# A change to a kernel

A Trainium2 kernel in raw Bass. Each change is traced through the code before it is run; then its result is given, and at the end why.

## The inputs

The reference program's inputs, by name, type and shape:

~~~text
L0_attn_hidden_states: float32 [1, 2048, 128]
L0_attn_Wq: float32 [128, 128]
L0_attn_Wk: float32 [128, 128]
L0_attn_Wv: float32 [128, 128]
L0_attn_Wg: float32 [128, 128]
L0_attn_Wo: float32 [128, 128]
L0_attn_lepe_w: float32 [128, 1, 5]
L0_attn_lepe_b: float32 [128]
L0_ffn_Wqkv: float32 [6, 128, 3072]
L0_ffn_q_scale: float32 [6, 64]
L0_ffn_k_scale: float32 [6, 64]
L0_ffn_Wo: float32 [6, 1024, 128]
L0_ffn_ln_g: float32 [6, 128]
L0_ffn_ln_b: float32 [6, 128]
L0_ffn_W1: float32 [6, 128, 682]
L0_ffn_b1: float32 [6, 682]
L0_ffn_W2: float32 [6, 341, 128]
L0_ffn_b2: float32 [6, 128]
~~~

## The kernel

This version passes the check below. Parts that the changes do not touch are left out, as marked.

~~~python
from contextlib import ExitStack
import concourse.bass as bass
import numpy as np
from concourse import mybir
F32 = mybir.dt.float32
F32R = mybir.dt.float32r
BF16 = mybir.dt.bfloat16
ALU = mybir.AluOpType
ACT = mybir.ActivationFunctionType
AX = mybir.AxisListType
P = 128
S = 2048
D = 128
T = 256
G = S // T
C = T // P
NCH = S // P
T1 = 512
G1 = S // T1
C1 = T1 // P
W = 32
NW = P // W
DEPTH = 6
N = DEPTH * G
H = 16
DH = 64
HALF = DH // 2
HQ = 4
HP = H // 2
INNER = H * DH
F = 341
FT = [(0, 128), (128, 128), (256, 85)]
KEYS = 2 * W
H1, DK = 8, 16
KLEPE = 5
NEG = -1e25
TINY = 1e-24
LN_EPS = 1e-5
QK_SCALE = 8.0
LG, LB, B1A, B1G, B2 = 0, 1, 2, 5, 8
VB, KB, QB = 0, 1, 2
HIGH = ("whv_done", "whk_done", "whq_done")
LOW = ("wlv_done", "wlk_done", "wlq_done")
PTB, WO, NORM, FF = 4, 5, 6, 7
SCHEDULE = """a_vs0 a_v0 a_vs1 b_lnq a_sqy0 a_sqx0 b_rcq a_v1 a_mx0 a_rot0 a_x0 a_my0 b_sub0 b_rq w_h1 b_scale0 a_sqy1
    b_max0 c_xs b_exp0 a_mx1 a_rot1 a_y0 c_xb b_nrm0 c_zsq a_sqx1 a_halo a_xs+1 a_my1 c_rs b_sum0 b_s0 b_scale1
    a_lnk b_rqt b_s1 a_sqy2 a_x1 b_pto0 b_sub1 c_zh a_rh a_y1 c_wo c_zl b_s2 c_mu b_s3 c_var a_norm0 a_x2 b_pto1
    a_rl a_rck a_y2 b_pt0 b_exp1 a_rot2 a_sqx2 b_max1 b_oto0 c_zn a_mx2 a_my2 b_sum1 c_gelu0 b_pt1 b_att0 b_nrm1
    b_att1 c_h0 w_l0 a_sp0 a_rot3 a_kn0 w_h0 a_xh+1 a_sp1 b_wo a_kn1 a_xl+1 a_x3 a_sqy3 b_pto2 a_y3 b_pt2 c_hm0
    c_h1 a_mx3 a_my3 w_l1 b_att2 c_hm1 c_gelu1 b_xb a_sqx3 b_pt3 c_h2 b_pto3 c_hm2 a_norm1 c_gelu2 b_att3 c_wh
    c_wl w_h2 c_fin c_down w_l2 b_oto1""".split()
LAG = {"w": 0, "a": 0, "b": 1, "c": 2}
def part(token):
    name, plus = (token[:-2], 1) if token.endswith("+1") else (token, 0)
    return name.rstrip("0123456789"), int(name[-1]) if name[-1].isdigit() else 0, LAG[token[0]] - plus
def run(parts, tail):
    for it in range(-1, N + 2):
        for name, i, lag in map(part, SCHEDULE):
            if name in parts and 0 <= it - lag < N:
                parts[name](it - lag, i)
        if it >= N:
            for g in range(G - 2) if it == N else (G - 2, G - 1):
                tail(g)
# ... lines 64 to 75 left out
    both = lambda a: np.concatenate([a, a], 1)
# ... lines 77 to 85 left out
    mask = np.where(np.stack([first, seen, np.roll(first, W, 0)], 1), 0.0, NEG)
    ind = np.zeros((P, W), f32)
    sel = np.zeros((P, HQ, P), f32)
# ... lines 89 to 102 left out
def program(nc, a):
    with ExitStack() as ctx:
        def sb(name, shape, dt=F32):
            return ctx.enter_context(nc.sbuf_tensor(name, shape, dt))
        def sem(name):
            return ctx.enter_context(nc.semaphore(name))
        ps = ctx.enter_context(nc.psum_tensor("ps", [P, 8, 512], F32))
        XA = sb("XA", [P, 1 + S])
        XB = sb("XB", [P, 1 + 2 * T])
        rope = sb("rope", [P, 2, 4, T])
        wh = sb("wh", [P, 3 * INNER], F32R)
        wl = sb("wl", [P, 3 * INNER], F32R)
        wo = sb("wo", [P, HP, D])
        w1h = sb("w1h", [P, 2 * F], F32R)
        w1l = sb("w1l", [P, 2 * F], F32R)
        w2 = sb("w2", [P, 3, D])
        veca = sb("veca", [P, 2, 4])
        vecc = sb("vecc", [P, 2, 9])
        Kt = sb("Kt", [P, 2, HQ, T])
        Kb = sb("Kb", [P, HP, T])
        Kh = sb("Kh", [P, HP, W])
        Qtb = sb("Qtb", [P, 2, 2, HQ, T])
        UV = sb("UV", [P, 2, 4, 2 * T])
        sq = sb("sq", [P, 2, 2, 2 * T])
        xs = sb("xs", [P, T])
        xh = sb("xh", [P, 2, T], F32R)
        xl = sb("xl", [P, 2, T], F32R)
        raw = sb("raw", [P, 3 * INNER])
        w1raw = sb("w1raw", [P, 2 * F])
        Vs = sb("Vs", [P, 2, C, 512])
        V2 = sb("V2", [P, 2, 4 * C, 512])
        E = sb("E", [P, C, HP, 2, KEYS])
        PT = sb("PT", [P, HP, P])
        OT = sb("OT", [P, C, HP, P])
        R = sb("R", [P, 2, T])
        Rh = sb("Rh", [P, T], F32R)
        Rl = sb("Rl", [P, T], F32R)
        rq = sb("rq", [P, C, HQ, HQ])
        mx = sb("mx", [P, C, H])
        rs = sb("rs", [P, C, H])
        ri = sb("ri", [P, C, H])
        zs = sb("zs", [P, T])
        zr = sb("zr", [P, T])
        zh = sb("zh", [P, T], F32R)
        zl = sb("zl", [P, T], F32R)
        hid = sb("hid", [P, 3, T])
        mask = sb("mask", [P, 3, KEYS], BF16)
        identb = sb("identb", [P, P], BF16)
        ident = sb("ident", [P, P])
        ind = sb("ind", [P, W])
        sel = sb("sel", [P, HQ, P], F32R)
        mean = sb("mean", [P, P])
        cen = sb("cen", [P, P])
        ln256 = sb("ln256", [P, 1])
        eps = sb("eps", [P, 1])
        zq = hid[:, 0, :]
        hf = D // 2
        V2flat = V2[:, :, :, :].rearrange("p a w n -> p (a w n)")
        xt = V2flat[:, 0:S].rearrange("p (c n) -> p c n", c=NCH)
        xn = V2flat[:, S:2 * S].rearrange("p (c n) -> p c n", c=NCH)
        vT = V2flat[:, 2 * S:3 * S + KLEPE - 1]
        xr = raw[:, 0:S].rearrange("p (c n) -> p c n", c=NCH)
        Qt = Qtb[:, 0, :, :, :]
        Qb = Qtb[:, 1, :, :, :].rearrange("p h j t -> p (h j) t")
        Qflat = Qtb[:, :, :, :, :].rearrange("p a h j t -> p (a h j t)")
        qT = Qflat[:, 0:S]
        wb = Qflat[:, S:S + 5 * P]
        kvs = Qflat[:, S + 5 * P:S + 6 * P]
        ksb = Qflat[:, S + 6 * P:S + 7 * P]
        blk = Qflat[:, S + 7 * P:S + 8 * P]
        lw = Qflat[:, S + 8 * P:S + 8 * P + KLEPE + 1]
        ksum = Qflat[:, S + 8 * P + 8:S + 8 * P + 9]
        vsum = Qflat[:, S + 8 * P + 9:S + 8 * P + 10]
        rope1 = rope[:, 0, :, :].rearrange("p i t -> p (i t)")[:, 0:NCH * 2 * DK].rearrange("p (c a n) -> p c a n", c=NCH, a=2)
        stats = E[:, 0, 0:4, :, :].rearrange("p j r n -> p (j r n)")[:, 0:6 * NCH].rearrange("p (c n) -> p c n", c=NCH)
        mv = E[:, 0, 4:8, :, :].rearrange("p j r n -> p (j r n)")[:, 0:2 * NCH].rearrange("p (c n) -> p c n", c=NCH)
        rstd1 = OT[:, 0, 0, 0:NCH]
        sqf = sq[:, :, :, :].rearrange("p a b n -> p (a b) n")
        Kst = Kt[:, :, :, :].rearrange("p h q t -> p (h q) t")
        SEMS = """const_in x_in b1_in scratch_out out_done
            bn_done mv_done rs1_done xn_done xT_done qkv1_done u1_done qk1_done v1_done kv_done kvs_done
            qT_done vTp_done vT_done f1_done cv_done o1_done y1_done x1_done memset_done pool_set sel_done
            tab_in w_in w1_in veca_in wo_in w2_in vecc_in whv_done whk_done whq_done wlv_done wlk_done wlq_done w1h_done w1l_done xa_done xs_done xh_done xl_done
            vproj_done vs_done v2_in v2_halo k_in q_in proj_done sq_done mul_done rot_done norm_done rc_done ln_done r_done
            rh_done rl_done rkb_done khat_done k_halo rqt_done rq_done s_done e_done m_done sub_done p_done rs_done
            ri_done pt_done pts_done pn_done o_done ots_done wo_done xb_done cb_done z_act mu_done
            zsq_done var_done zln_done rstd_done zn_done zb_done zh_done zl_done h_done gelu_done hm_done w2_done
            fin_done fin_sum""".split()
        s = {name: sem(name) for name in SEMS}
        block = ctx.enter_context(nc.Block())
        @block.sync
        def _(e):
# ... lines 195 to 203 left out
            def weights_a(l):
                if l:
                    for low in LOW:
                        e.wait_ge(s[low], l)
                    e.wait_ge(s["mul_done"], (l - 1) * G * 16)
                e.dma_start(raw[:, :], a["Wqkv"][l]).then_inc(s["w_in"], 16)
                e.dma_start(veca[:, l % 2, :], a["veca"][l]).then_inc(s["veca_in"], 16)
            def weights_b(l):
                if l:
                    e.wait_ge(s["wo_done"], l * G * C)
                e.dma_start(wo[:, :, :], a["Wo2"][l]).then_inc(s["wo_in"], 16)
            def weights_c(l):
                if l:
                    e.wait_ge(s["w1l_done"], l)
                    e.wait_ge(s["xa_done"], l * G)
                e.dma_start(w1raw[:, :], a["W1"][l]).then_inc(s["w1_in"], 16)
                e.dma_start(vecc[:, l % 2, :], a["vecc"][l]).then_inc(s["vecc_in"], 16)
            def weights_d(l):
                if l:
                    e.wait_ge(s["w2_done"], l * G)
                e.dma_start(w2[:, :, :], a["W2"][l]).then_inc(s["w2_in"], 16)
            def tables(m):
                if m:
                    e.wait_ge(s["tab_in"], m * 16)
                if m >= 2:
                    e.wait_ge(s["mul_done"], (m - 1) * 16)
                e.dma_start(rope[:, m % 2, :, :], a["c_rope"][m % G]).then_inc(s["tab_in"], 16)
            def windows(m):
# ... lines 232 to 236 left out
                for r in range(2):
# ... lines 238 to 240 left out
                    for w in range(NW - 1):
                        e.dma_start(V2[r * DH:r * DH + W, m % 2, C * w + C:C * w + 2 * C, :],
                                    Vs[w * W:(w + 1) * W, r, :, :]).then_inc(s["v2_in"], 16)
                    e.dma_start(V2[r * DH:r * DH + W, m % 2, 1, :], Vs[P - W:P, r, 0, :]).then_inc(s["v2_in"], 16)
            def halo(m):
                e.wait_ge(s["v2_in"], (m + 1) * 256)
                if m:
                    e.wait_ge(s["o_done"], (m - 1) * C + 1)
                for r in range(2):
                    e.dma_start(V2[r * DH:r * DH + W, 1 - m % 2, 0, :],
                                V2[r * DH + W:(r + 1) * DH, m % 2, 4 * C - 1, :]).then_inc(s["v2_halo"], 16)
            def keys(m):
                e.wait_ge(s["khat_done"], m * 2 + 2)
                e.wait_ge(s["k_halo"], m + 1)
                if m:
                    e.wait_ge(s["s_done"], m * C)
                for hq in range(HQ):
                    for half in range(2):
                        p0, j0 = hq // 2 * DH + half * W, hq % 2 * HQ
                        e.dma_start(Kb[p0:p0 + W, j0:j0 + HQ, :],
                                    Kt[hq * W:(hq + 1) * W, half, :, :]).then_inc(s["k_in"], 16)
            def queries(m):
                e.wait_ge(s["rot_done"], m * 8 + 8)
                if m:
                    e.wait_ge(s["s_done"], m * C)
                for hq in range(HQ):
                    for half in range(2):
                        p0, j0 = hq // 2 * DH + half * W, hq % 2 * HQ
                        e.dma_start(Qb[p0:p0 + W, j0:j0 + HQ, :],
                                    Qt[hq * W:(hq + 1) * W, half, :, :]).then_inc(s["q_in"], 16)
# ... lines 271 to 303 left out
        def _(e):
            def mm(out, lhsT, rhs, start=True, stop=True, **kw):
                return e.matmul(out, lhsT, rhs, start=start, stop=stop, **kw)
            def mm3(out, hi, lo, mh, ml, start=True, stop=True):
                mm(out, hi, mh, start, False)
                mm(out, lo, mh, False, False)
                return mm(out, hi, ml, False, stop)
            e.wait_ge(s["const_in"], 64)
            e.wait_ge(s["memset_done"], 6)
            for g in range(G1):
                for c in range(C1):
                    e.wait_ge(s["xn_done"], g * C1 + c + 1)
                    ins = e.transpose(ps[:, g, c * P:(c + 1) * P], xn[:, g * C1 + c, :], ident[:, :])
                ins.then_inc(s["xT_done"], 1)
            e.wait_ge(s["b1_in"], 16 * 8)
            def kv_sums(c):
                e.wait_ge(s["qk1_done"], c + 1)
                e.wait_ge(s["v1_done"], c + 1)
                b = c % 2
                k_t = UV[:, b, 1, P:2 * P]
                v_t = sqf[:, b, 0:P]
                mm(ps[:, 2, 0:P + 1], k_t, sqf[:, b, 0:P + 1], c == 0, c == NCH - 1)
                mm(ps[:, 3, 0:1], v_t, sqf[:, b, P:P + 1], c == 0, c == NCH - 1)
                if c >= 4 and c % 2 == 0:
                    e.wait_ge(s["qT_done"], c // 2 - 1)
                e.transpose(ps[:, 4 + (c // 2) % 2, (c % 2) * P:(c % 2 + 1) * P], UV[:, b, 1, 0:P],
                            ident[:, :]).then_inc(s["kv_done"], 1)
            e.wait_ge(s["xa_done"], G)
            for c in range(NCH):
# ... lines 333 to 335 left out
                mm(ps[:, c % 2, 0:2 * P], XA[:, 1 + c * P:1 + (c + 1) * P], wb[:, 0:2 * P])
                mm(ps[:, 6 + c % 2, 0:P], XA[:, 1 + c * P:1 + (c + 1) * P], wb[:, 2 * P:3 * P]).then_inc(s["qkv1_done"], 1)
                if c >= 1:
                    kv_sums(c - 1)
# ... lines 340 to 342 left out
            for g in range(G1):
                if g >= 2:
                    e.wait_ge(s["vT_done"], g - 1)
                mm(ps[:, g % 2, :], wb[:, 2 * P:3 * P], XA[:, 1 + g * T1:1 + (g + 1) * T1]).then_inc(s["vTp_done"], 1)
            e.wait_ge(s["kvs_done"], 4)
            e.wait_ge(s["qT_done"], NCH // 2)
            for g in range(G1):
                if g >= 1:
                    e.wait_ge(s["o1_done"], g)
                mm(ps[:, 4, :], wb[:, 3 * P:4 * P], XA[:, 1 + g * T1:1 + (g + 1) * T1])
                mm(ps[:, 5, :], kvs, qT[:, g * T1:(g + 1) * T1])
                mm(ps[:, 6, :], ksb, qT[:, g * T1:(g + 1) * T1]).then_inc(s["f1_done"], 1)
                e.wait_ge(s["o1_done"], g + 1)
                if g >= 1:
                    e.wait_ge(s["x1_done"], g)
                for c in range(C1):
                    ins = mm(ps[:, 7, c * P:(c + 1) * P], sqf[:, 3, c * P:(c + 1) * P], wb[:, 4 * P:5 * P])
                ins.then_inc(s["y1_done"], 1)
            e.wait_ge(s["x1_done"], G1)
            e.wait_ge(s["sel_done"], 4)
            def a_v(m, c):
                xs = slice(c * P, (c + 1) * P)
                if c == 0:
                    e.wait_ge(s["xl_done"], m + 1)
                if c == 0 and m % G == 0:
                    e.wait_ge(s["wlv_done"], m // G + 1)
                for r in range(2):
                    if c == 1:
                        e.wait_ge(s["vs_done"], m * 4 + r + 1)
                    elif m and r == 0:
                        e.wait_ge(s["sq_done"], m * 8)
                    elif m:
                        e.wait_ge(s["mul_done"], m * 16)
                    cols = slice(VB * INNER + r * 512, VB * INNER + (r + 1) * 512)
                    mm3(ps[:, r, :], xh[:, m % 2, xs], xl[:, m % 2, xs], wh[:, cols], wl[:, cols]).then_inc(s["vproj_done"], 1)
            def project(m, p, half):
                for i in range(2):
                    c0 = (KB if p < 2 else QB) * INNER + half * 512 + (2 * (p % 2) + i) * P
                    ins = mm3(ps[:, half, i * T:(i + 1) * T], wh[:, c0:c0 + P], wl[:, c0:c0 + P], xh[:, m % 2, :],
                              xl[:, m % 2, :])
                ins.then_inc(s["proj_done"], 1)
            def a_x(m, p):
                if p % 2 == 0 and m % G == 0:
                    e.wait_ge(s[LOW[KB + p // 2]], m // G + 1)
                if p == 0:
                    e.wait_ge(s["vs_done"], m * 4 + 3)
                elif p == 3:
                    e.wait_ge(s["khat_done"], m * 2 + 1)
                else:
                    e.wait_ge(s["sq_done"], m * 8 + 2 * p)
                project(m, p, 0)
            def a_y(m, p):
                if p == 0:
                    e.wait_ge(s["vs_done"], m * 4 + 4)
                elif p == 3:
                    e.wait_ge(s["khat_done"], m * 2 + 2)
                else:
                    e.wait_ge(s["mul_done"], m * 16 + 4 * p)
                project(m, p, 1)
            def a_norm(m, side):
                e.wait_ge(s["sq_done"], m * 8 + 4 * side + 4)
                if side:
                    e.wait_ge(s["rc_done"], m * 2 + 1)
                elif m:
                    e.wait_ge(s["rq_done"], m)
                for half in range(2):
                    for q in range(HQ):
                        ins = mm(ps[q * W:(q + 1) * W, NORM, side * T:(side + 1) * T], ind[:, :],
                                 sq[:, q // 2, half, q % 2 * T:(q % 2 + 1) * T], half == 0, half == 1,
                                 tile_position=(0, q * W))
                ins.then_inc(s["norm_done"], 1)
            def a_sp(m, b):
                e.wait_ge(s["rl_done"], m + 1)
                if b == 0:
                    e.wait_ge(s["sq_done"], m * 8 + 6)
                else:
                    e.wait_ge(s["mul_done"], m * 16 + 12)
                for i in range(2):
                    out = ps[:, b, i * T:(i + 1) * T]
                    mm(out, sel[:, 2 * b + i, :], Rh[:, :], True, False)
                    ins = mm(out, sel[:, 2 * b + i, :], Rl[:, :], False, True)
                ins.then_inc(s["rkb_done"], 1)
            def b_rqt(n, _):
                e.wait_ge(s["r_done"], n * 2 + 2)
                for c in range(C):
                    ins = e.transpose(ps[:, NORM, T + c * P:T + (c + 1) * P], R[:, 1, c * P:(c + 1) * P], ident[:, :])
                ins.then_inc(s["rqt_done"], 1)
            def b_s(n, i):
                c, heads = i // 2, range(i % 2 * HQ, i % 2 * HQ + HQ)
                chosen = 0 if n % G == 0 and c == 0 else 1
                if i % 2 == 0:
                    if i == 2:
                        e.wait_ge(s["e_done"], n * C + c)
                    elif n:
                        e.wait_ge(s["ots_done"], n * 4)
                    for r in range(2):
                        if i == 0 and r == 1:
                            e.wait_ge(s["k_in"], n * 128 + 128)
                        for w in range(NW):
                            g = (w + r) % NW
                            rows, v = slice(g * W, (g + 1) * W), chosen if chosen else 2 * r
                            mm(ps[w * W:(w + 1) * W, 2 + r, :].rearrange("p (j k) -> p j k", j=HP), identb[rows, rows],
                               mask[rows, v:v + 1, :].broadcast_to([W, HP, KEYS]), True, False, skip_group_check=True,
                               tile_position=(g * W, w * W))
                if i == 0:
                    e.wait_ge(s["q_in"], n * 128 + 128)
                for h in heads:
                    for r in range(2):
                        for w in range(NW):
                            c0 = c * P + w * W
                            rows = slice(r * DH, (r + 1) * DH)
                            spans = [(Kb[rows, h, c0 - W:c0 + W], 0, KEYS)] if c0 else [
                                (Kh[rows, h, :], 0, W), (Kb[rows, h, 0:W], W, KEYS)]
                            for k, k0, k1 in spans:
                                ins = mm(ps[w * W:(w + 1) * W, 2 + r, h * KEYS + k0:h * KEYS + k1], Qb[rows, h, c0:c0 + W],
                                         k, False, True, skip_group_check=True, tile_position=(r * DH, w * W))
                if i % 2:
                    ins.then_inc(s["s_done"], 1)
            def b_pt(n, i):
                c = i // 2
                if i % 2 == 0:
                    e.wait_ge(s["pn_done"], n * C + c + 1)
                if n or i:
                    e.wait_ge(s["pts_done"], n * 4 + i)
                for h in range(HQ):
                    if i == 1 and h == HQ - 1:
                        e.wait_ge(s["v2_in"], n * 256 + 256)
                    ins = e.transpose(ps[:, PTB, h * P:(h + 1) * P], E[:, c, i % 2 * HQ + h, :, :], ident[:, :])
                ins.then_inc(s["pt_done"], 1)
            def b_att(n, i):
                c, heads = i // 2, range(i % 2 * HQ, i % 2 * HQ + HQ)
                if i == 0:
                    e.wait_ge(s["e_done"], n * C + C)
                elif i == 2:
                    e.wait_ge(s["ots_done"], n * 4 + 2)
                if i % 2 == 0:
                    mm(ps[:, 2, 0:1], identb[:, :], identb[:, 0:1])
                e.wait_ge(s["pts_done"], n * 4 + i + 1)
                for h in heads[::2]:
                    for w in range(NW):
                        for r, h in ((0, h), (1, h + 1), (0, h + 1), (1, h)):
                            rows = slice(r * DH, (r + 1) * DH)
                            ins = mm(ps[h % 2 * DH:(h % 2 + 1) * DH, 2 + r, h // 2 * P + w * W:h // 2 * P + (w + 1) * W],
                                     V2[rows, n % 2, C * w + c, h * DH:(h + 1) * DH], PT[rows, h, w * W:(w + 1) * W],
                                     tile_position=(r * DH, h % 2 * DH))
                if i % 2:
                    ins.then_inc(s["o_done"], 1)
            def out_proj(n, c):
                if c == 0 and n % G == 0:
                    e.wait_ge(s["wo_in"], n // G * 16 + 16)
                if c:
                    e.wait_ge(s["xb_done"], n * C + 1)
                elif n:
                    e.wait_ge(s["zn_done"], n)
                e.wait_ge(s["ots_done"], n * 4 + 2 * c + 2)
                for h in range(HP):
                    ins = mm(ps[:, WO, 0:P], wo[:, h, :], OT[:, c, h, :], h == 0, h == HP - 1)
                ins.then_inc(s["wo_done"], 1)
            def b_wo(n, _):
                out_proj(n, 0)
            def c_wo(j, _):
                out_proj(j, 1)
            def c_mu(j, _):
                e.wait_ge(s["z_act"], j * 2 + 2)
                mm(ps[:, WO, 0:T], cen[:, :], zs[:, :]).then_inc(s["mu_done"], 1)
            def c_var(j, _):
                e.wait_ge(s["zsq_done"], j + 1)
                mm(ps[:, WO, T:2 * T], mean[:, :], zq[:, :]).then_inc(s["var_done"], 1)
            def c_h(j, i):
                f0, width = FT[i]
# ... lines 513 to 519 left out
                for r, c0 in ((0, F + f0), (1, f0)):
                    ins = mm3(ps[0:width, FF, r * T:(r + 1) * T], w1h[:, c0:c0 + width], w1l[:, c0:c0 + width], zh[:, :],
                              zl[:, :])
                ins.then_inc(s["h_done"], 1)
            def c_down(j, _):
                e.wait_ge(s["hm_done"], j * 3 + 3)
                if j % G == 0:
                    e.wait_ge(s["w2_in"], j // G * 16 + 16)
                for i, (_, width) in enumerate(FT):
                    ins = mm(ps[:, FF, 0:T], w2[0:width, i, :], hid[0:width, i, :], i == 0, i == 2)
                ins.then_inc(s["w2_done"], 1)
            def tail(g):
                e.wait_ge(s["xa_done"], DEPTH * G + g + 1)
                if g >= 2:
                    e.wait_ge(s["fin_sum"], g - 1)
                else:
                    e.wait_ge(s["sq_done"], N * 8)
                    e.wait_ge(s["mul_done"], N * 16)
                for c in range(C):
                    ins = e.transpose(ps[:, g % 2, c * P:(c + 1) * P], XA[:, 1 + g * T + c * P:1 + g * T + (c + 1) * P],
                                      ident[:, :])
                ins.then_inc(s["fin_done"], 1)
            run({"a_v": a_v, "a_x": a_x, "a_y": a_y, "a_norm": a_norm, "a_sp": a_sp, "b_rqt": b_rqt, "b_s": b_s, "b_pt": b_pt,
                 "b_att": b_att, "b_wo": b_wo, "c_wo": c_wo, "c_mu": c_mu, "c_var": c_var, "c_h": c_h,
                 "c_down": c_down}, tail)
        @block.vector
        def _(e):
# ... lines 547 to 556 left out
                e.wait_ge(s["bn_done"], c + 1)
                e.bn_aggr(mv[:, c, :], stats[:, c, :]).then_inc(s["mv_done"], 1)
            e.wait_ge(s["mv_done"], NCH)
            e.tensor_scalar(rstd1, mv[:, :, 1], LN_EPS, None, ALU.add).then_inc(s["mv_done"], 1)
            e.wait_ge(s["rs1_done"], 2)
            for c in range(NCH):
                e.tensor_scalar(xn[:, c, :], xt[:, c, :], mv[:, c, 0:1], rstd1[:, c:c + 1], ALU.subtract,
                                ALU.mult).then_inc(s["xn_done"], 1)
            e.wait_ge(s["const_in"], 64)
            e.tensor_copy(sel[:, :, :], Kst[:, 0:HQ, 0:P]).then_inc(s["sel_done"], 1)
            e.tensor_copy(mask[:, :, :], Kst[:, 0:3, P:P + KEYS]).then_inc(s["sel_done"], 1)
            e.tensor_copy(identb[:, :], ident[:, :]).then_inc(s["sel_done"], 1)
            e.tensor_scalar(cen[:, :], ident[:, :], -1.0 / D, None, ALU.add).then_inc(s["sel_done"], 1)
            for g in range(G1):
                e.wait_ge(s["xT_done"], g + 1)
                e.tensor_copy(XA[:, 1 + g * T1:1 + (g + 1) * T1], ps[:, g, :]).then_inc(s["xa_done"], 2)
            e.wait_ge(s["b1_in"], 16 * 8)
            hd = DK // 2
            for c in range(NCH):
                e.wait_ge(s["qkv1_done"], c + 1)
                if c >= 2:
                    e.wait_ge(s["qk1_done"], c - 1)
                src = ps[:, c % 2, 0:2 * P].rearrange("p (h d) -> p h d", d=DK)
                u = UV[:, c % 2, 0, 0:2 * P].rearrange("p (h d) -> p h d", d=DK)
                v = UV[:, c % 2, 0, 2 * P:4 * P].rearrange("p (h d) -> p h d", d=DK)
# ... lines 582 to 623 left out
            def multiply(m, p, half):
                side, l = p // 2, m // G
                for i in range(2):
                    slot, table = ((0, 0), (1, 1), (2, 1), (3, 0))[2 * half + i]
                    t0 = (2 if side == 0 else 0) + table
                    e.scalar_tensor_tensor(UV[:, p % 2, slot, :].rearrange("p (i t) -> p i t", i=2),
                                           ps[:, half, :].rearrange("p (i t) -> p i t", i=2),
                                           veca[:, l % 2, 2 * side + half:2 * side + half + 1],
                                           rope[:, m % 2, t0:t0 + 1, :].broadcast_to([P, 2, T]), ALU.mult,
                                           ALU.mult).then_inc(s["mul_done"], 1)
            def a_mx(m, p):
                if p == 0:
                    e.wait_ge(s["tab_in"], m * 16 + 16)
                if p == 0 and m % G == 0:
                    e.wait_ge(s["veca_in"], m // G * 16 + 16)
                if m or p >= 2:
                    e.wait_ge(s["rot_done"], m * 8 + 2 * p - 2)
                e.wait_ge(s["proj_done"], m * 8 + 2 * p + 1)
                multiply(m, p, 0)
            def a_my(m, p):
                e.wait_ge(s["sq_done"], m * 8 + 2 * p + 1)
                multiply(m, p, 1)
            def clamp(step, side):
                e.wait_ge(s["norm_done"], step * 2 + side + 1)
                if step and side == 0:
                    e.wait_ge(s["rl_done"], step)
                elif step:
                    e.wait_ge(s["rqt_done"], step)
                e.tensor_scalar(R[:, side, :], ps[:, NORM, side * T:(side + 1) * T], TINY, None,
                                ALU.max).then_inc(s["rc_done"], 1)
            def a_rck(m, _):
                clamp(m, 0)
            def b_rcq(n, _):
                clamp(n, 1)
            def a_kn(m, b):
                e.wait_ge(s["rkb_done"], m * 2 + b + 1)
                e.wait_ge(s["rot_done"], m * 8 + 2 * b + 2)
                k = Kt[:, :, 2 * b:2 * b + 2, :]
                r = ps[:, b:b + 1, :].rearrange("p o (i t) -> p o i t", i=2)
                e.tensor_tensor(k, r.broadcast_to([P, 2, 2, T]), k, ALU.mult).then_inc(s["khat_done"], 1)
            def b_rq(n, _):
                e.wait_ge(s["rqt_done"], n + 1)
                rqt = ps[:, NORM, T:T + C * P].rearrange("p (c q r) -> p c r q", c=C, q=HQ)
                e.tensor_scalar(rq[:, :, :, :], rqt[:, :, 0:HQ, :], QK_SCALE, None, ALU.mult).then_inc(s["rq_done"], 1)
            def heads(x):
                return x.rearrange("p j r k -> p (j r) k")
            def b_scale(n, c):
                e.wait_ge(s["s_done"], n * C + c + 1)
                e.wait_ge(s["rq_done"], n + 1)
                if n:
                    e.wait_ge(s["pt_done"], (n - 1) * 4 + 2 * c + 2)
                by_row = rq[:, c].rearrange("p h q -> p (h q)").rearrange("p (r j) -> p r j", r=2)
                e.tensor_tensor(E[:, c].rearrange("p j r k -> p r j k"),
                                ps[:, 2:4, :].rearrange("p r (j k) -> p r j k", k=KEYS),
                                by_row.unsqueeze(3).broadcast_to([P, 2, HP, KEYS]), ALU.mult).then_inc(s["e_done"], 1)
            def b_max(n, c):
                e.wait_ge(s["e_done"], n * C + c + 1)
                e.tensor_reduce(mx[:, c], heads(E[:, c]), AX.X, ALU.max).then_inc(s["m_done"], 1)
            def b_sum(n, c):
                e.wait_ge(s["p_done"], n * C + c + 1)
                e.tensor_reduce(rs[:, c], heads(E[:, c]), AX.X, ALU.add).then_inc(s["rs_done"], 1)
                e.wait_ge(s["rs_done"], n * C + c + 1)
                e.reciprocal(ri[:, c], rs[:, c]).then_inc(s["ri_done"], 1)
            def residual(n, c):
                e.wait_ge(s["wo_done"], n * C + c + 1)
                x0 = 1 + n % 2 * T + c * P
                e.tensor_tensor(XB[:, x0:x0 + P], ps[:, WO, 0:P], XA[:, n % G * T + c * P + 1:n % G * T + (c + 1) * P + 1],
                                ALU.add).then_inc(s["xb_done"], 1)
                if c == 0 and n % G == 0:
                    e.memset(XB[:, 0:1], 0.0).then_inc(s["cb_done"], 1)
                elif c == 0 and n % 2 == 0:
                    e.wait_ge(s["xb_done"], n * C)
                    e.tensor_copy(XB[:, 0:1], XB[:, 2 * T:2 * T + 1]).then_inc(s["cb_done"], 1)
            def b_xb(n, _):
                residual(n, 0)
            def c_xb(j, _):
                residual(j, 1)
            def c_zn(j, _):
                e.wait_ge(s["rstd_done"], j + 1)
                if j % G == 0:
                    e.wait_ge(s["vecc_in"], j // G * 16 + 16)
                e.scalar_tensor_tensor(zs[:, :], ps[:, WO, 0:T], vecc[:, j // G % 2, LG:LG + 1], zr[:, :], ALU.mult,
                                       ALU.mult).then_inc(s["zn_done"], 1)
            def c_hm(j, i):
                width = FT[i][1]
                e.wait_ge(s["gelu_done"], j * 3 + i + 1)
                e.scalar_tensor_tensor(hid[0:width, i, :], ps[0:width, FF, T:2 * T],
                                       vecc[0:width, j // G % 2, B1A + i:B1A + i + 1], hid[0:width, i, :], ALU.add,
                                       ALU.mult).then_inc(s["hm_done"], 1)
            def c_fin(j, _):
                e.wait_ge(s["w2_done"], j + 1)
                e.wait_ge(s["xs_done"], min(j + 2, N) * 2)
                x0 = 1 + j % 2 * T
                e.scalar_tensor_tensor(XA[:, j % G * T + 1:j % G * T + T + 1], ps[:, FF, 0:T],
                                       vecc[:, j // G % 2, B2:B2 + 1], XB[:, x0:x0 + T], ALU.add,
                                       ALU.add).then_inc(s["xa_done"], 1)
            def tail(g):
                e.wait_ge(s["scratch_out"], 32)
                e.wait_ge(s["fin_done"], g + 1)
                xg = xr[:, g * C:(g + 1) * C, :]
                e.tensor_tensor(xg, ps[:, g % 2, 0:T].rearrange("p (c n) -> p c n", c=C), xg, ALU.add).then_inc(s["fin_sum"], 1)
# ... lines 725 to 728 left out
        def _(e):
            def act(out, in_, f=ACT.Copy, **kw):
                return e.activation(out, in_, f, **kw)
            def logarithm_and_exponential():
                e.preload_act_table_set("natural_log_exp_and_others")
# ... lines 734 to 740 left out
            def high_parts(i):
                o = slice(i * INNER, (i + 1) * INNER)
                act(wh[:, o], raw[:, o]).then_inc(s[HIGH[i]], 1)
# ... lines 744 to 746 left out
            def q_transposed(pr):
                e.wait_ge(s["kv_done"], 2 * pr + 2)
                act(qT[:, pr * 2 * P:(pr + 1) * 2 * P], ps[:, 4 + pr % 2, 0:2 * P]).then_inc(s["qT_done"], 1)
# ... lines 750 to 762 left out
            def w_h(k, i):
                l = k // G + 1
                if k % G == G - 1 and l < DEPTH:
                    e.wait_ge(s["w_in"], l * 16 + 16)
                    if i == VB:
                        e.wait_ge(s["vproj_done"], k * 4 + 4)
                    else:
                        e.wait_ge(s["proj_done"], k * 8 + 4 * i)
                    high_parts(i)
            def c_wh(j, _):
                l = j // G + 1
                if j % G == G - 1 and l < DEPTH:
                    e.wait_ge(s["w1_in"], l * 16 + 16)
                    e.wait_ge(s["h_done"], j * 3 + 3)
                    act(w1h[:, :], w1raw[:, :]).then_inc(s["w1h_done"], 1)
            def a_xs(m, _):
                x0 = m % G * T
                e.wait_ge(s["xa_done"], m + 1)
                if m:
                    e.wait_ge(s["xl_done"], m)
                act(xs[0:hf, :], XA[0:hf, x0 + 1:x0 + 1 + T]).then_inc(s["xs_done"], 1)
                act(xs[hf:, :], XA[hf:, x0:x0 + T]).then_inc(s["xs_done"], 1)
            def a_xh(m, _):
                e.wait_ge(s["xs_done"], m * 2 + 2)
                if m >= 2:
                    e.wait_ge(s["proj_done"], (m - 1) * 8)
                act(xh[:, m % 2, :], xs[:, :]).then_inc(s["xh_done"], 1)
            def a_halo(m, _):
                if m % G:
                    e.wait_ge(s["k_in"], m * 128)
                    e.wait_ge(s["s_done"], (m - 1) * C + 1)
                    act(Kh[:, :, :], Kb[:, :, T - W:]).then_inc(s["k_halo"], 1)
            def a_vs(m, c):
                if c == 0 and m:
                    e.wait_ge(s["v2_in"], m * 256)
                for r in range(2):
                    e.wait_ge(s["vproj_done"], m * 4 + 2 * c + r + 1)
                    act(Vs[:, r, c, :], ps[:, r, :]).then_inc(s["vs_done"], 1)
            def a_sqy(m, p):
                e.wait_ge(s["proj_done"], m * 8 + 2 * p + 2)
                if m or p >= 2:
                    e.wait_ge(s["norm_done"], m * 2 + p // 2)
                act(sq[:, p % 2, 1, :], ps[:, 1, :], ACT.Square).then_inc(s["sq_done"], 1)
            def a_sqx(m, p):
                e.wait_ge(s["mul_done"], m * 16 + 4 * p + 2)
                act(sq[:, p % 2, 0, :], ps[:, 0, :], ACT.Square).then_inc(s["sq_done"], 1)
            def inverse_root(step, side):
                e.wait_ge(s["rc_done"], step * 2 + side + 1)
                act(R[:, side, :], R[:, side, :], ACT.Ln, scale=2.0 ** 16).then_inc(s["ln_done"], 1)
                e.wait_ge(s["ln_done"], step * 2 + side + 1)
                act(R[:, side, :], R[:, side, :], ACT.Exp, scale=-0.5, bias=ln256[:, 0:1]).then_inc(s["r_done"], 1)
            def a_lnk(m, _):
                inverse_root(m, 0)
            def b_lnq(n, _):
                inverse_root(n, 1)
            def a_rh(m, _):
                e.wait_ge(s["r_done"], m * 2 + 1)
                if m:
                    e.wait_ge(s["rkb_done"], m * 2)
                act(Rh[:, :], R[:, 0, :]).then_inc(s["rh_done"], 1)
            def b_exp(n, c):
                e.wait_ge(s["sub_done"], n * C + c + 1)
                act(E[:, c], E[:, c], ACT.Exp).then_inc(s["p_done"], 1)
            def b_pto(n, i):
                e.wait_ge(s["pt_done"], n * 4 + i + 1)
                if i % 2 == 0 and (i or n):
                    e.wait_ge(s["o_done"], n * C + i // 2)
                act(PT[:, i % 2 * HQ:i % 2 * HQ + HQ, :], ps[:, PTB, :]).then_inc(s["pts_done"], 1)
            def b_oto(n, c):
                for i in range(2):
                    if i == 0:
                        e.wait_ge(s["o_done"], n * C + c + 1)
                    if i == 0 and n:
                        e.wait_ge(s["wo_done"], (n - 1) * C + c + 1)
                    act(OT[:, c, 4 * i:4 * i + 4, :], ps[:, 2 + i, :]).then_inc(s["ots_done"], 1)
            def c_xs(j, _):
                x0 = j % 2 * T
                e.wait_ge(s["xb_done"], j * C + C)
                e.wait_ge(s["cb_done"], j // 2 + 1)
                if j:
                    e.wait_ge(s["zl_done"], j)
                act(zs[0:hf, :], XB[0:hf, x0 + 1:x0 + 1 + T]).then_inc(s["z_act"], 1)
                act(zs[hf:, :], XB[hf:, x0:x0 + T]).then_inc(s["z_act"], 1)
            def c_zsq(j, _):
                e.wait_ge(s["mu_done"], j + 1)
                act(zq[:, :], ps[:, WO, 0:T], ACT.Square).then_inc(s["zsq_done"], 1)
            def c_rs(j, _):
                e.wait_ge(s["var_done"], j + 1)
                act(zr[:, :], ps[:, WO, T:2 * T], ACT.Ln, bias=eps[:, 0:1]).then_inc(s["zln_done"], 1)
                e.wait_ge(s["zln_done"], j + 1)
                act(zr[:, :], zr[:, :], ACT.Exp, scale=-0.5).then_inc(s["rstd_done"], 1)
            def c_zh(j, _):
                e.wait_ge(s["zn_done"], j + 1)
                act(zs[:, :], zs[:, :], ACT.Identity, bias=vecc[:, j // G % 2, LB:LB + 1]).then_inc(s["zb_done"], 1)
                e.wait_ge(s["zb_done"], j + 1)
                act(zh[:, :], zs[:, :]).then_inc(s["zh_done"], 1)
            def c_gelu(j, i):
                width = FT[i][1]
                e.wait_ge(s["h_done"], j * 3 + i + 1)
                act(hid[0:width, i, :], ps[0:width, FF, 0:T], ACT.Gelu,
                    bias=vecc[0:width, j // G % 2, B1G + i:B1G + i + 1]).then_inc(s["gelu_done"], 1)
                if i == 2:
                    logarithm_and_exponential()
# ... lines 866 to 869 left out
        def _(e):
            e.memset(ln256[:, :], float(np.log(256.0))).then_inc(s["pool_set"], 1)
            e.memset(eps[:, :], LN_EPS).then_inc(s["pool_set"], 1)
            def low_parts(i):
                o = slice(i * INNER, (i + 1) * INNER)
                e.tensor_tensor(wl[:, o], raw[:, o], wh[:, o], ALU.subtract).then_inc(s[LOW[i]], 1)
# ... lines 876 to 880 left out
            def w_l(k, i):
                l = k // G + 1
                if k % G == G - 1 and l < DEPTH:
                    e.wait_ge(s[HIGH[i]], l + 1)
                    low_parts(i)
            def c_wl(j, _):
                l = j // G + 1
                if j % G == G - 1 and l < DEPTH:
                    e.wait_ge(s["w1h_done"], l + 1)
                    e.tensor_tensor(w1l[:, :], w1raw[:, :], w1h[:, :], ALU.subtract).then_inc(s["w1l_done"], 1)
            def a_xl(m, _):
                e.wait_ge(s["xh_done"], m + 1)
                e.tensor_tensor(xl[:, m % 2, :], xs[:, :], xh[:, m % 2, :], ALU.subtract).then_inc(s["xl_done"], 1)
            def a_halo(m, _):
                if m % G == 0:
                    if m:
                        e.wait_ge(s["s_done"], (m - 1) * C + 1)
                    e.memset(Kh[:, :, :], 0.0).then_inc(s["k_halo"], 1)
            def a_rot(m, p):
                if p == 0:
                    e.wait_ge(s["sel_done"], 4)
                if m and p % 2 == 0:
                    e.wait_ge(s["k_in" if p == 0 else "q_in"], m * 128)
                q = 2 * (p % 2)
                for half, (x, y, op, count) in enumerate(((0, 2, ALU.subtract, 3), (3, 1, ALU.add, 4))):
                    e.wait_ge(s["mul_done"], m * 16 + 4 * p + count)
                    dst = (Kt if p < 2 else Qt)[:, half, q:q + 2, :]
                    u, v = (UV[:, p % 2, i, :].rearrange("p (i t) -> p i t", i=2) for i in (x, y))
                    e.tensor_tensor(dst, u, v, op).then_inc(s["rot_done"], 1)
            def a_rl(m, _):
                e.wait_ge(s["rh_done"], m + 1)
                e.tensor_tensor(Rl[:, :], R[:, 0, :], Rh[:, :], ALU.subtract).then_inc(s["rl_done"], 1)
            def b_sub(n, c):
                e.wait_ge(s["m_done"], n * C + c + 1)
                ev = E[:, c].rearrange("p j r k -> p (j r) k")
                e.tensor_tensor(ev, ev, mx[:, c].unsqueeze(2).broadcast_to([P, H, KEYS]), ALU.subtract).then_inc(s["sub_done"], 1)
            def c_zl(j, _):
                e.wait_ge(s["zh_done"], j + 1)
                e.tensor_tensor(zl[:, :], zs[:, :], zh[:, :], ALU.subtract).then_inc(s["zl_done"], 1)
            def b_nrm(n, c):
                e.wait_ge(s["ri_done"], n * C + c + 1)
                ev = E[:, c].rearrange("p j r k -> p (j r) k")
                e.tensor_tensor(ev, ev, ri[:, c].unsqueeze(2).broadcast_to([P, H, KEYS]), ALU.mult).then_inc(s["pn_done"], 1)
            run({"b_nrm": b_nrm, "w_l": w_l, "c_wl": c_wl, "c_zl": c_zl, "a_xl": a_xl, "a_halo": a_halo, "a_rot": a_rot, "a_rl": a_rl, "b_sub": b_sub},
                lambda g: None)
def kernel(**inputs):
# ... lines 927 to 931 left out
    A = lambda k: inp["L0_attn_" + k]
    B = lambda k: inp["L0_ffn_" + k]
# ... lines 934 to 946 left out
    halves = lambda x: _np.tile(x.reshape(DEPTH, 1, 2, HALF), (1, HQ, 1, 1)).transpose(0, 1, 3, 2).reshape(DEPTH, P, 2)
# ... lines 948 to 957 left out
    aps = {k: nc.dram_tensor("in_" + k, v.shape, _mybir.dt.from_np(v.dtype), kind="ExternalInput").ap()
           for k, v in arrays.items()}
    aps["out"] = nc.dram_tensor("out_0", (S, D), _mybir.dt.float32, kind="ExternalOutput").ap()
    aps["scratch"] = nc.dram_tensor("scratch", (S, D), _mybir.dt.float32, kind="Internal").ap()
# ... lines 962 to 965 left out
~~~

## The check

Each version is built for the chip and then run in the instruction-level simulator with its race detector on. The run must end, and the outputs must be finite and agree with the reference within bounds. A version can fail by a data race, a semaphore race, a deadlock, NaN or inf, wrong values, a read of memory that it has not written, or a refusal by the build. The simulator fills memory that was never written with NaN and refuses most reads of bytes that still belong to an earlier tile.

## Change 1, to the kernel above

~~~diff
--- before.py
+++ after.py
@@ -42,13 +42,13 @@
 HIGH = ("whv_done", "whk_done", "whq_done")
 LOW = ("wlv_done", "wlk_done", "wlq_done")
 PTB, WO, NORM, FF = 4, 5, 6, 7
-SCHEDULE = """a_vs0 a_v0 a_vs1 b_lnq a_sqy0 a_sqx0 b_rcq a_v1 a_mx0 a_rot0 a_x0 a_my0 b_sub0 b_rq w_h1 b_scale0 a_sqy1
-    b_max0 c_xs b_exp0 a_mx1 a_rot1 a_y0 c_xb b_nrm0 c_zsq a_sqx1 a_halo a_xs+1 a_my1 c_rs b_sum0 b_s0 b_scale1
-    a_lnk b_rqt b_s1 a_sqy2 a_x1 b_pto0 b_sub1 c_zh a_rh a_y1 c_wo c_zl b_s2 c_mu b_s3 c_var a_norm0 a_x2 b_pto1
-    a_rl a_rck a_y2 b_pt0 b_exp1 a_rot2 a_sqx2 b_max1 b_oto0 c_zn a_mx2 a_my2 b_sum1 c_gelu0 b_pt1 b_att0 b_nrm1
-    b_att1 c_h0 w_l0 a_sp0 a_rot3 a_kn0 w_h0 a_xh+1 a_sp1 b_wo a_kn1 a_xl+1 a_x3 a_sqy3 b_pto2 a_y3 b_pt2 c_hm0
-    c_h1 a_mx3 a_my3 w_l1 b_att2 c_hm1 c_gelu1 b_xb a_sqx3 b_pt3 c_h2 b_pto3 c_hm2 a_norm1 c_gelu2 b_att3 c_wh
-    c_wl w_h2 c_fin c_down w_l2 b_oto1""".split()
+SCHEDULE = """a_vs0 a_v0 a_vs1 b_lnq a_sqy0 a_sqx0 b_rcq a_v1 a_mx0 a_rot0 a_x0 a_my0 b_sub0 b_rq w_h1 b_scale0 a_sqy1 b_max0
+    c_xs b_exp0 a_mx1 a_rot1 a_y0 c_xb b_nrm0 c_zsq a_sqx1 a_halo a_xs+1 a_my1 c_rs b_sum0 b_s0 b_scale1 a_lnk b_rqt
+    b_s1 a_sqy2 a_x1 b_pto0 b_sub1 c_zh a_rh a_y1 c_wo c_zl b_s2 c_mu b_s3 c_var a_norm0 a_x2 b_pto1 a_rl a_rck a_y2
+    b_pt0 b_exp1 a_rot2 a_sqx2 b_max1 b_oto0 c_zn a_mx2 a_my2 b_sum1 c_gelu0 b_pt1 b_att0 b_nrm1 b_att1 c_h0 w_l0
+    a_sp0 a_rot3 w_h0 a_xh+1 b_wo a_sp1 a_kn0 a_kn1 a_xl+1 a_x3 a_sqy3 b_pto2 a_y3 b_pt2 c_hm0 c_h1 a_mx3 a_my3 w_l1
+    b_att2 c_hm1 c_gelu1 b_xb a_sqx3 b_pt3 c_h2 b_pto3 c_hm2 a_norm1 c_gelu2 b_att3 c_wh c_wl w_h2 c_fin c_down w_l2
+    b_oto1""".split()
 LAG = {"w": 0, "a": 0, "b": 1, "c": 2}
 def part(token):
     name, plus = (token[:-2], 1) if token.endswith("+1") else (token, 0)
@@ -118,9 +118,13 @@
         w2 = sb("w2", [P, 3, D])
         veca = sb("veca", [P, 2, 4])
         vecc = sb("vecc", [P, 2, 9])
-        Kt = sb("Kt", [P, 2, HQ, T])
-        Kb = sb("Kb", [P, HP, T])
-        Kh = sb("Kh", [P, HP, W])
+        KK = sb("KK", [P, HP * W + 2 * HP * T])
+        Kh = KK[:, 0:HP * W].rearrange("p (h k) -> p h k", h=HP)
+        Kb = KK[:, HP * W:HP * (W + T)].rearrange("p (h t) -> p h t", h=HP)
+        Kt = KK[:, HP * (W + T):HP * (W + 2 * T)].rearrange("p (x q t) -> p x q t", x=2, q=HQ)
+        def last_and_first(rows, h):
+            step = HP * W + h * (T - W)
+            return KK[rows, h * W:h * W + 2 * step].rearrange("p (a k) -> p a k", a=2)[:, :, 0:W]
         Qtb = sb("Qtb", [P, 2, 2, HQ, T])
         UV = sb("UV", [P, 2, 4, 2 * T])
         sq = sb("sq", [P, 2, 2, 2 * T])
@@ -148,6 +152,7 @@
         hid = sb("hid", [P, 3, T])
         mask = sb("mask", [P, 3, KEYS], BF16)
         identb = sb("identb", [P, P], BF16)
+        fourb = sb("fourb", [P, P], BF16)
         ident = sb("ident", [P, P])
         ind = sb("ind", [P, W])
         sel = sb("sel", [P, HQ, P], F32R)
@@ -178,7 +183,7 @@
         mv = E[:, 0, 4:8, :, :].rearrange("p j r n -> p (j r n)")[:, 0:2 * NCH].rearrange("p (c n) -> p c n", c=NCH)
         rstd1 = OT[:, 0, 0, 0:NCH]
         sqf = sq[:, :, :, :].rearrange("p a b n -> p (a b) n")
-        Kst = Kt[:, :, :, :].rearrange("p h q t -> p (h q) t")
+        Kst = KK[:, HP * (W + T):HP * (W + 2 * T)].rearrange("p (x t) -> p x t", x=HP)
         SEMS = """const_in x_in b1_in scratch_out out_done
             bn_done mv_done rs1_done xn_done xT_done qkv1_done u1_done qk1_done v1_done kv_done kvs_done
             qT_done vTp_done vT_done f1_done cv_done o1_done y1_done x1_done memset_done pool_set sel_done
@@ -359,7 +364,7 @@
                     ins = mm(ps[:, 7, c * P:(c + 1) * P], sqf[:, 3, c * P:(c + 1) * P], wb[:, 4 * P:5 * P])
                 ins.then_inc(s["y1_done"], 1)
             e.wait_ge(s["x1_done"], G1)
-            e.wait_ge(s["sel_done"], 4)
+            e.wait_ge(s["sel_done"], 6)
             def a_v(m, c):
                 xs = slice(c * P, (c + 1) * P)
                 if c == 0:
@@ -411,16 +416,18 @@
                                  sq[:, q // 2, half, q % 2 * T:(q % 2 + 1) * T], half == 0, half == 1,
                                  tile_position=(0, q * W))
                 ins.then_inc(s["norm_done"], 1)
-            def a_sp(m, b):
+            def a_sp(m, i):
                 e.wait_ge(s["rl_done"], m + 1)
-                if b == 0:
-                    e.wait_ge(s["sq_done"], m * 8 + 6)
-                else:
-                    e.wait_ge(s["mul_done"], m * 16 + 12)
-                for i in range(2):
-                    out = ps[:, b, i * T:(i + 1) * T]
-                    mm(out, sel[:, 2 * b + i, :], Rh[:, :], True, False)
-                    ins = mm(out, sel[:, 2 * b + i, :], Rl[:, :], False, True)
+                for x in range(2):
+                    for b in range(2):
+                        if x == 0 and i == 0 and b == 0:
+                            e.wait_ge(s["sq_done"], m * 8 + 6)
+                        elif x == 0 and i == 0:
+                            e.wait_ge(s["mul_done"], m * 16 + 12)
+                        q = 2 * b + i
+                        rows = slice(q * W, (q + 1) * W)
+                        ins = mm(ps[:, b, i * T:(i + 1) * T], sel[rows, q, :], (Rh, Rl)[x][rows, :], x == 0, x == 1,
+                                 tile_position=(q * W, 0))
                 ins.then_inc(s["rkb_done"], 1)
             def b_rqt(n, _):
                 e.wait_ge(s["r_done"], n * 2 + 2)
@@ -438,11 +445,17 @@
                     for r in range(2):
                         if i == 0 and r == 1:
                             e.wait_ge(s["k_in"], n * 128 + 128)
+                        if chosen:
+                            rows = slice(r * DH, r * DH + W)
+                            mm(ps[:, 2 + r, :].rearrange("p (j k) -> p j k", j=HP), fourb[rows, :],
+                               mask[rows, 1:2, :].broadcast_to([W, HP, KEYS]), True, False, skip_group_check=True,
+                               tile_position=(r * DH, 0))
+                            continue
                         for w in range(NW):
                             g = (w + r) % NW
-                            rows, v = slice(g * W, (g + 1) * W), chosen if chosen else 2 * r
+                            rows = slice(g * W, (g + 1) * W)
                             mm(ps[w * W:(w + 1) * W, 2 + r, :].rearrange("p (j k) -> p j k", j=HP), identb[rows, rows],
-                               mask[rows, v:v + 1, :].broadcast_to([W, HP, KEYS]), True, False, skip_group_check=True,
+                               mask[rows, 2 * r:2 * r + 1, :].broadcast_to([W, HP, KEYS]), True, False, skip_group_check=True,
                                tile_position=(g * W, w * W))
                 if i == 0:
                     e.wait_ge(s["q_in"], n * 128 + 128)
@@ -451,11 +464,10 @@
                         for w in range(NW):
                             c0 = c * P + w * W
                             rows = slice(r * DH, (r + 1) * DH)
-                            spans = [(Kb[rows, h, c0 - W:c0 + W], 0, KEYS)] if c0 else [
-                                (Kh[rows, h, :], 0, W), (Kb[rows, h, 0:W], W, KEYS)]
-                            for k, k0, k1 in spans:
-                                ins = mm(ps[w * W:(w + 1) * W, 2 + r, h * KEYS + k0:h * KEYS + k1], Qb[rows, h, c0:c0 + W],
-                                         k, False, True, skip_group_check=True, tile_position=(r * DH, w * W))
+                            k = Kb[rows, h, c0 - W:c0 + W].rearrange("p (a k) -> p a k", a=2) if c0 else last_and_first(rows, h)
+                            ins = mm(ps[w * W:(w + 1) * W, 2 + r, h * KEYS:(h + 1) * KEYS].rearrange("p (a k) -> p a k", a=2),
+                                     Qb[rows, h, c0:c0 + W], k, False, True, skip_group_check=True,
+                                     tile_position=(r * DH, w * W))
                 if i % 2:
                     ins.then_inc(s["s_done"], 1)
             def b_pt(n, i):
@@ -465,18 +477,16 @@
                 if n or i:
                     e.wait_ge(s["pts_done"], n * 4 + i)
                 for h in range(HQ):
+                    if i == 0 and h == 1:
+                        e.wait_ge(s["e_done"], n * C + C)
                     if i == 1 and h == HQ - 1:
                         e.wait_ge(s["v2_in"], n * 256 + 256)
+                    if i == 2 and h == 1:
+                        e.wait_ge(s["ots_done"], n * 4 + 2)
                     ins = e.transpose(ps[:, PTB, h * P:(h + 1) * P], E[:, c, i % 2 * HQ + h, :, :], ident[:, :])
                 ins.then_inc(s["pt_done"], 1)
             def b_att(n, i):
                 c, heads = i // 2, range(i % 2 * HQ, i % 2 * HQ + HQ)
-                if i == 0:
-                    e.wait_ge(s["e_done"], n * C + C)
-                elif i == 2:
-                    e.wait_ge(s["ots_done"], n * 4 + 2)
-                if i % 2 == 0:
-                    mm(ps[:, 2, 0:1], identb[:, :], identb[:, 0:1])
                 e.wait_ge(s["pts_done"], n * 4 + i + 1)
                 for h in heads[::2]:
                     for w in range(NW):
@@ -566,6 +576,10 @@
             e.tensor_copy(sel[:, :, :], Kst[:, 0:HQ, 0:P]).then_inc(s["sel_done"], 1)
             e.tensor_copy(mask[:, :, :], Kst[:, 0:3, P:P + KEYS]).then_inc(s["sel_done"], 1)
             e.tensor_copy(identb[:, :], ident[:, :]).then_inc(s["sel_done"], 1)
+            for r in range(2):
+                rows = slice(r * DH, r * DH + W)
+                e.tensor_copy(fourb[rows, :].rearrange("p (g k) -> p g k", g=NW),
+                              ident[rows, rows].unsqueeze(1).broadcast_to([W, NW, W])).then_inc(s["sel_done"], 1)
             e.tensor_scalar(cen[:, :], ident[:, :], -1.0 / D, None, ALU.add).then_inc(s["sel_done"], 1)
             for g in range(G1):
                 e.wait_ge(s["xT_done"], g + 1)
@@ -656,7 +670,7 @@
             def b_rcq(n, _):
                 clamp(n, 1)
             def a_kn(m, b):
-                e.wait_ge(s["rkb_done"], m * 2 + b + 1)
+                e.wait_ge(s["rkb_done"], m * 2 + 2)
                 e.wait_ge(s["rot_done"], m * 8 + 2 * b + 2)
                 k = Kt[:, :, 2 * b:2 * b + 2, :]
                 r = ps[:, b:b + 1, :].rearrange("p o (i t) -> p o i t", i=2)
@@ -898,7 +912,7 @@
                     e.memset(Kh[:, :, :], 0.0).then_inc(s["k_halo"], 1)
             def a_rot(m, p):
                 if p == 0:
-                    e.wait_ge(s["sel_done"], 4)
+                    e.wait_ge(s["sel_done"], 6)
                 if m and p % 2 == 0:
                     e.wait_ge(s["k_in" if p == 0 else "q_in"], m * 128)
                 q = 2 * (p % 2)
~~~

### Trace

1. The hunks, in order.
- SCHEDULE: most of it is re-wrapped. The real move is `a_sp0 a_rot3 w_h0 a_xh+1 b_wo a_sp1 a_kn0 a_kn1`, where it was `a_sp0 a_rot3 a_kn0 w_h0 a_xh+1 a_sp1 b_wo a_kn1`.
- Kt, Kb and Kh become views of `KK`, and `last_and_first` is new.
- `fourb` is a new bf16 [128,128] buffer.
- Kst becomes a view of KK.
- The PE gate on `sel_done` goes from 4 to 6.
- `a_sp` uses K=32 row tiles over banks 0 and 1.
- `b_s` masks use one 32x128 matmul per bank when `chosen`. Its scores use one matmul with a two-block key operand.
- `b_pt`/`b_att`: two waits move and a dummy matmul goes.
- Vector writes `fourb` with two `sel_done` increments.
- `a_kn` waits for `m * 2 + 2`.
- `a_rot` waits for `sel_done` 6.

2. Space. Do KK and fourb fit? The printed buffers before the change come to 52572 words, or 210288 bytes per partition. KK holds 256 + 4096 = 4352 words, the same as 256 + 2048 + 2048. fourb adds 256 bytes, giving 210544 against about 212992 usable. That leaves 2448 bytes, ample for small alignment padding.

3. KK views. Kh is words 0:256, Kb 256:2304, Kt 2304:4352. Kst is 2304:4352 as [8,256], the same flattening as the old Kt. The Vector reads `Kst[:, 0:HQ, 0:P]` and `Kst[:, 0:3, P:P + KEYS]` keep their shapes.
- `last_and_first`, h=0: step 256, slice 0:512; blocks start at 0 (Kh head 0) and 256 (Kb head 0).
- h=3: step 928, slice 96:1952; blocks at 96 and 1024 = 256 + 3·256.
- h=7: step 1824, slice 224:3872; blocks at 224 and 2048 = 256 + 7·256. The slice ends inside 4352.

After `[:, :, 0:W]` only the two 32-word blocks are read. Partitions come from dim 0 alone.

4. Ordering of those reads. Kh is filled by `a_halo`, and `keys` waits `k_halo` before incrementing `k_in`. In `b_s`, `k_in` ≥ n·128+128 is awaited at i=0, r=1, above the new `continue`, so it survives on both paths and stands before every score. `a_halo` overwrites Kh after `s_done` ≥ (m-1)·C+1, and only c=0 calls `last_and_first`. The next `keys` overwrites Kb after `s_done` ≥ m·C. These hold.

5. The score output view [32,2,32] covers 64 consecutive columns, matching old spans 0:32 and 32:64. Old c0=0 made two matmuls with start False; the new one touches the same columns and bits. For c0=32 the Kb slice is 0:64, as before.

6. fourb: does every read have a writer? Vector writes partitions 0:32 and 64:96, four copies of a 32x32 identity taken from `ident[rows, rows]`; input and output start in the same quadrant. The reads are `fourb[rows, :]` with those rows only. Increments: sel, mask, identb, two fourb, cen, total 6, equal to both new waits. The PE gate precedes `run`.

7. Mask values. Output row w·32+i now takes mask[r·64+i, 1]. Before, it took mask[((w+r)%4)·32+i, 1]. Is `seen` the same for each window? Its construction is left out. The old code fed window w from block w for r=0 and block w+1 for r=1, both meaning the same key mask, while only `first` is rolled. That fits a mask repeating every 32 rows. Variant 0/2 keeps its old path with `2 * r`. One start=True matmul of 512 columns over 128 partitions clears and sets the whole bank, as the four did.

8. b_att waits. The dummy carried `e_done` ≥ n·2+2 (scale of c=1 has read banks 2 and 3) and `ots_done` ≥ n·4+2. They now stand in `b_pt` 0 and 2 at h=1, ahead of `b_att0` and `b_att2` on the same PE queue. Deadlock? `b_scale1` needs `s_done` from `b_s3` and the previous step's `pt_done`, both issued before `b_pt0`. `ots_done` n·4+2 comes from `b_oto0` after `b_att1`, and `b_att1` precedes `b_pt2`; ACT has `b_oto0` before `b_pto2`. No cycle. The dummy's written element was overwritten by `b_att` with start=True, so nothing consumed it.

9. a_sp. Does K=32 lose terms? `norm` places group q's heads on partitions 32q:32q+32, so only those rows of R can belong to group q in `sel[:, q, :]`; the construction of sel is left out. Call i=0 writes q=0 into bank 0 columns 0:256 and q=2 into bank 1; call i=1 writes q=1 and q=3 into columns 256:512. Each Rh start is followed by its Rl accumulate before another start in that bank. `sq_done` m·8+6 and `mul_done` m·16+12 are awaited in call 0, ahead of call 1. `rkb_done` reaches 2m+2 after call 1, and both `a_kn` wait for exactly that before reading whole banks. `a_rh` still waits `rkb_done` m·2.

10. Moved b_wo. It waits `zn_done` n and `ots_done` n·4+2. `c_zn` sits before `a_kn0` on Vector and `b_oto0` earlier on ACT, so delaying `a_sp1` behind `b_wo` closes no loop. `a_x3` and `a_y3` wait `khat_done` after `a_kn`.

11. Row tiles. The Trainium skill says TensorE writes from different row tiles into one bank and quadrant must not overlap. Within each a_sp call the two tiles use banks 0 and 1. Between calls, q=0 and q=1 share bank 0 at different columns. For m ≥ 1, `b_wo` puts eight full-array matmuls between them. At m=0 there is no n=-1, so `a_sp1` follows `a_sp0` directly; q=1 could start while q=0's Rl matmul streams. The bytes are disjoint, and the skill states that matmuls start and end in program order. The exposure remains open as a chip-level bank conflict.

12. Weighing. Semaphore counts, addresses, initialisation and space all close. The riskiest new access is the first step's back-to-back row tiles in banks 0 and 1. Its accumulation groups end before the next starts, and `rkb_done` covers all readers. If anything fails, a bank conflict there is met first. The forecast is a narrow pass.

Verdict before the run: it passes the check (chance of passing: 60 in 100).

### Result

The version failed with a data race.

~~~text
PsumBankConflict: PSUM bank conflict (core 0): PE WRITE(ps) and the earlier PE WRITE(ps) both use PSUM bank 0, partitions 0-31, and nothing orders them: the earlier instruction is PE instruction #187 and engine PE is only synchronized with PE instructions through #184. PSUM collision: two Tensor Engine matmuls from different row tiles (stationary operands at SBUF partitions 0 and 32, tiling mode 32x128) write the same PSUM bank quadrant (partitions 0-127 and 0-127) without ordering. The PE array runs different row tiles of one tiling mode concurrently; on trn2 this is NRT error 1004 (PSUM_COLLISION) at 4 or more fp32 columns per matmul and silently wrong sums at 1-2 columns.
Prior Instruction I-2720 :  PE Matmult out=[dt.float32@ps_set:[[4096, 128], [1, 256]]] in=[dt.float32r@Rl_set:[[256, 32], [1, 256]], dt.float32r@sel_set:[[512, 32], [1, 128]]] start_tensor_calc=False stop_tensor_calc=True tile_size=(32, 128) tile_position=(0, 0) 
Current Instruction I-2723 :  PE Matmult wait:S[rl_done]>=1 out=[dt.float32@ps_set+256:[[4096, 128], [1, 256]]] in=[dt.float32r@Rh_set+8192:[[256, 32], [1, 256]], dt.float32r@sel_set+16512:[[512, 32], [1, 128]]] start_tensor_calc=True stop_tensor_calc=False tile_size=(32, 128) tile_position=(32, 0) 
~~~

## Trying a fix

Step 11 found it: instruction I-2720, PE #187, is the `Rl` matmul of q=0 at row tile 0, and I-2723 is the `Rh` matmul of q=1 at row tile 32. One repair is to make `a_sp1` wait for the completion of `a_sp0`.

~~~diff
--- before.py
+++ after.py
@@ -419,4 +419,6 @@
             def a_sp(m, i):
                 e.wait_ge(s["rl_done"], m + 1)
+                if i:
+                    e.wait_ge(s["rkb_done"], m * 2 + 1)
                 for x in range(2):
                     for b in range(2):
~~~

The increment sits on the last matmul of call 0, after #187 on the same queue, so reaching 2m+1 orders both row tiles before call 1, at every step. Call 1 raises the count to 2m+2 only after the wait, so no increment races it, and the awaited matmul is already issued, so it cannot deadlock. Remaining risks are faults the early stop hid: the `fourb` masks, the two-block keys and the left-out mask construction. Chance of passing: 86 in 100.

The patched version passed the check.

The run confirms that the patched version passes; it was not run on a chip. The patch cures the fault: `a_sp1` now starts only after call 0's last matmul completes, which covers bank 1 as well as bank 0. It gives up any overlap of the two calls. It does so at every step, although the failing run shows the conflict only at m=0. No other printed place needs the wait.

## Why change 1 failed

A skill page and the message give the deciding rule: different row tiles of one tiling mode may not write one bank × quadrant at the same time, and software must order them; disjoint columns do not help. Before the change `a_sp` used full 128-row matmuls, one row tile, so queue order sufficed. A chip is exposed too: the skill page records error 1004 at four or more fp32 columns, and these matmuls write 256.

The trace in hindsight. Step 11 went wrong. It found the exact place, then softened it with "The bytes are disjoint" and "matmuls start and end in program order".

Neither clears the hazard. The collision is per bank × quadrant, disjoint columns included. Program order still allows overlap: the Trainium skill's page on TensorE gives starts about 4 ns apart for different row tiles. At m=0 the only wait between the two calls is the repeated `rl_done` ≥ 1, already met before call 0, and it says nothing about call 0's matmuls.

Step 12 called it the riskiest access, yet relied on "Its accumulation groups end before the next starts", which is issue order and not completion. Its "`rkb_done` covers all readers" concerns the Vector reads and says nothing about a second PE writer.

The missing `b_wo` at m=0 follows from `part`, `run` and the `LAG` of 1 for `b`, and no wait there covers call 0's matmuls, so the verdict should have been that it fails the check. Step 11 left it "open as a chip-level bank conflict", but the check's race detector reports it. The 52572 words of step 2 hold on a recount.

To carry over. When a full-array matmul is split into row tiles, list for every PSUM bank × quadrant the row tiles of one tiling mode that write it, and require that a wait on completion or an explicit drain orders the writes of different ones. Check the first trip, where work that usually separates them may be skipped.
